# A change to a kernel

A Trainium2 kernel in raw Bass. Each change is traced through the code before it is run; then its result is given, and at the end why.

## The inputs

From the reference program:

~~~python
kernel_name = 'mk_hybrid_d1_jaxref_r4_4eb8dd'
~~~

The reference program's inputs, by name, type and shape:

~~~text
L0_attn_a_x: float32 [4, 1024, 256]
L0_attn_a_Wq: float32 [256, 256]
L0_attn_a_Wk: float32 [256, 256]
L0_attn_a_Wv: float32 [256, 256]
L0_attn_a_Wo: float32 [256, 256]
L0_attn_b_w_qkv: float32 [768, 256]
L0_attn_b_w_fc: float32 [256, 256]
L0_attn_b_b_fc: float32 [256]
L0_attn_b_gamma: float32 [256]
L0_attn_b_beta: float32 [256]
L0_ffn_norm_scale: float32 [256]
L0_ffn_gate_w: float32 [256, 8]
L0_ffn_gate_b: float32 [8]
L0_ffn_mlp1_w: float32 [8, 256, 1024]
L0_ffn_mlp1_b: float32 [8, 1024]
L0_ffn_mlp2_w: float32 [8, 512, 256]
L0_ffn_mlp2_b: float32 [8, 256]
~~~

## The kernel

This version passes the check below. Parts that the changes do not touch are left out, as marked.

~~~python
from contextlib import ExitStack
import concourse.bass as bass
from concourse import mybir
F32 = mybir.dt.float32
BF16 = mybir.dt.bfloat16
I32 = mybir.dt.int32
ALU = mybir.AluOpType
ACT = mybir.ActivationFunctionType
AX = mybir.AxisListType
P = 128
B, S, D = 4, 1024, 256
T = B * S
NT = T // P
KD = D // P
EPS = 1e-5
H, DK = 16, 16
HG = 4
U = B * H // HG
QB = S // P
PAD = 32
NEG = -1e30
Q_PART = (0, 0, 0, 1, 1, 2)
K_PART = (0, 1, 2, 0, 1, 0)
Q_RUNS = ((0, 0, 3), (3, 1, 2), (5, 2, 1))
ROWS = len(Q_PART) * DK
MROWS = 3
E, I = 8, 512
KI = I // P
LIMIT, ALPHA = 7.0, 1.702
MT = 2 * T // P + E
SLOTS = MT * P
def paired(eng, count, body, lead=1):
    pairs = count // 2
    for i in range(lead):
        for s in range(2):
            body(2 * i + s, s, i == 0, i == pairs - 1)
    if pairs > lead + 1:
        with eng.Fori(lead, pairs - 1, 1) as i:
            for s in range(2):
                body(2 * i + s, s, False, False)
    for s in range(2):
        body(count - 2 + s, s, False, True)
# ... lines 43 to 50 left out
class Mem:
    def __init__(self, nc, ctx, tag="", spent=None, whole=None):
        self.nc, self.ctx, self.tag, self.spent, self.whole = nc, ctx, tag, spent, whole
    def sb(self, name, shape, dt=F32):
        return self.ctx.enter_context(self.nc.sbuf_tensor(self.tag + name, shape, dt))
    def ps(self, name, shape, dt=F32):
        return self.ctx.enter_context(self.nc.psum_tensor(self.tag + name, shape, dt))
    def sem(self, name):
        s = self.ctx.enter_context(self.nc.semaphore(self.tag + name))
        if self.spent is not None:
            assert s.num not in [t.num for t in self.spent], "a spent semaphore is used again"
            self.spent.append(s)
        return s
    def pool_dma_sem(self, name):
        return self.whole.enter_context(self.nc.semaphore(self.tag + name))
def project_qkv(nc, mem, g, x_dram, qk_dram, v_dram):
# ... lines 67 to 73 left out
    part = mem.sb("part", [P, 2, 3, 512], BF16)
# ... lines 75 to 80 left out
    w_in = mem.sem("w_in")
    x_in = [mem.sem(f"x_in{s}") for s in range(2)]
    stats_done, mv_done, std_done, rstd_done = (mem.sem(s) for s in ("stats_d", "mv_d", "std_d", "rstd_d"))
# ... lines 84 to 89 left out
    with nc.Block() as block:
# ... lines 91 to 129 left out
        def _(pool):
            pool.memset(vpad[:, :, :, :, DK:PAD], 0.0).then_inc(pad_done, 1)
            pool.wait_ge(pad_done, 1)
            pool.memset(vpad[:, :, :, :, DK:DK + 1], 1.0).then_inc(pad_done, 1)
            def step(c, s, first, last):
                for m in range(4):
                    slot = m % 2
                    pool.wait_ge(mid_done, 4 * c + m + 1)
                    pool.tensor_tensor(part[:, slot, 2], rest[:, slot], part[:, slot, 1],
                                       ALU.subtract).then_inc(lo_done, 1)
            paired(pool, CH, step)
        @block.scalar
        def _(act):
            def root(c, s):
                act.wait_ge(mv_done, c + 1)
                act.activation(std[:, s, :], mv[:, s, :, 1], ACT.Sqrt, bias=g["eps"][:, :]).then_inc(std_done, 1)
            root(0, 0)
            def step(c, s, first, last):
                act.wait_ge(t_done, c + 1)
                act.copy(nT[:, s, 1, :], p_t[:, 1, :]).then_inc(nT1_done, 1)
                for m in range(4):
# ... lines 151 to 154 left out
                    act.copy(part[:, slot, 0], p_qk[:, slot, :]).then_inc(hi_done, 1)
                    act.wait_ge(rest_done, 4 * c + m + 1)
                    act.copy(part[:, slot, 1], rest[:, slot]).then_inc(mid_done, 1)
# ... lines 158 to 167 left out
        def _(dve):
            def statistics(c, s):
                for t in range(4):
                    last = dve.bn_stats(stats[:, t, :], tile_of(g["X"], c * 4 + t))
# ... lines 172 to 176 left out
            def inverse(c, s):
                dve.wait_ge(std_done, c + 1)
# ... lines 179 to 182 left out
                    last = dve.tensor_scalar(n[:, s, t, :], tile_of(g["X"], c * 4 + t), mv[:, s, t, 0:1],
                                             rstd[:, s, t:t + 1], ALU.subtract, ALU.mult)
# ... lines 185 to 191 left out
            def step(c, s, first, last):
# ... lines 193 to 199 left out
                for m in range(4):
# ... lines 201 to 206 left out
                    dve.tensor_tensor(rest[:, slot], p_qk[:, slot, :], part[:, slot, 0],
                                      ALU.subtract).then_inc(rest_done, 1)
# ... lines 209 to 223 left out
        def _(pe):
            pe.wait_ge(w_in, 48)
# ... lines 226 to 253 left out
def sn_items():
# ... lines 255 to 267 left out
                items.append(([(h, qb, 512, w, j * w) for j, h in enumerate(hs)], hs, w, qb + 4))
            else:
                for h in hs:
                    items.append(([(h, qb, 512, w, 0)], (h,), w, qb + 4))
# ... lines 272 to 278 stand in the diff
    steps = [(kb, h) for kb in range(4) for h in range(HG)] + [(kb, h) for kb in range(4, QB) for h in (0, 2)]
    NS = len(steps)
    ends = [max(i for i, st in enumerate(steps) if st[0] == kb) + 1 for kb in range(QB)]
    LOADS = 16 * 2 * len(Q_RUNS)
    Kst = mem.sb("Kst", [P, 3, HG, S], BF16)
# ... lines 284 to 294 left out
    p_mT = p_sn[0:MROWS * HG * QB, MT_ITEM % 2, :].bitcast(BF16)[:, 4 * P:5 * P]
    kq_in, v_in, m_in, ones_done = (mem.sem(s) for s in ("kq_in", "v_in", "m_in", "ones_d"))
    sn_done, sn_read, mx_step, mp_done = (mem.sem(s) for s in ("sn_d", "sn_r", "mx_step", "mp_d"))
    mr_done, mT_done = (mem.sem(s) for s in ("mr_d", "mT_d"))
# ... lines 299 to 304 stand in the diff
        @block.sync
        def _(sp):
            def load(u, s):
                for c, r, n in Q_RUNS:
                    k_part = qk_dram[1, bass.ds(u, 1), 0:n * DK, :, :].rearrange("u p h t -> p (u h t)")
                    q_part = qk_dram[0, bass.ds(u, 1), r * DK:(r + 1) * DK, :, :].rearrange("u d h t -> u d (h t)")
                    sp.dma_start(Kst[c * DK:(c + n) * DK, s, :, :].rearrange("p h t -> p (h t)"), k_part
# ... lines 312 to 314 left out
            def load_v(u, s):
                sp.dma_start(Vst[:, s], v_dram[bass.ds(u, 1), :, :].rearrange("u (k p) d -> p (u k) d", p=P)
# ... lines 317 to 329 left out
            def step(u, s):
                if not (isinstance(u, int) and u >= U - 2):
                    if is_first(u):
                        sp.wait_ge(kq_in, LOADS * 2)
                    else:
                        sp.wait_ge(st_done, NS * u)
                    sp.nop(nofuse=True)
# ... lines 337 to 339 left out
                    sp.nop(nofuse=True)
                    sp.wait_ge(v_in, 16 * (u + 2))
                    sp.nop(nofuse=True)
# ... lines 343 to 352 stand in the diff
                    diag = Pt[:, kb % 2, :, kb * P:(kb + 1) * P]
                    pool.nop(nofuse=True)
                    pool.affine_select(out=diag, in_=diag, compare_op=ALU.is_ge, fill=0.0, base=0,
                                       pattern=[[0, HG], [1, P]], channel_multiplier=-1).then_inc(mask_done, 1)
# ... lines 357 to 362 stand in the diff
                    act.wait_ge(o_out[c], 16 * u)
                act.copy(OT[:, c, :], p_o[:, c, :]).then_inc(o_copied[c], 1)
            def store(u, c):
                act.wait_ge(o_copied[c], u + 1)
                act.dma_start(o_dram[bass.ds(u, 1), :, c * 512:(c + 1) * 512].rearrange("u p t -> (u p) t"),
                              OT[:, c, :]).then_inc(o_out[c], 16)
            def step(u, s, first, last):
                for i, (kb, h) in enumerate(steps):
                    act.wait_ge(st_done, NS * u + i + 1)
# ... lines 372 to 395 left out
        def _(dve):
# ... lines 397 to 399 left out
            def maxima(u, s):
                for k, (_, hs, w, place) in enumerate(items):
                    dve.wait_ge(sn_done, NI * u + k + 1)
                    dve.tensor_reduce(mx[:, hs[0]:hs[-1] + 1, place],
                                      p_sn[:, k % 2, 0:w * len(hs)].rearrange("p (h w) -> p h w", w=w),
                                      AX.X, ALU.max).then_inc(sn_read, 1)
# ... lines 406 to 410 left out
                dve.tensor_scalar(mpart[:, 0], mx[:, :, 0:8], -1.0, None, ALU.mult).then_inc(mx_step, 1)
                dve.wait_ge(mx_step, 4 * u + 2)
                dve.scalar_tensor_tensor(out=mrest[:, :, :], in0=mx[:, :, 0:8], scalar=-1.0, in1=mpart[:, 0],
                                         op0=ALU.mult, op1=ALU.subtract).then_inc(mx_step, 1)
                dve.wait_ge(mx_step, 4 * u + 3)
# ... lines 416 to 421 stand in the diff
        def _(pe):
            def scores_by_query(u, s, k):
                segments, hs, w, place = items[k]
# ... lines 425 to 445 left out
            def scores_by_key(u, s, i):
# ... lines 447 to 457 left out
                mm.then_inc(st_done, 1)
# ... lines 459 to 474 left out
            for i, (kb, h) in enumerate(steps):
                work.append(("scores", i, None, (QB - kb) * (1 if kb < 4 else 2)))
                if i + 1 == ends[0]:
                    work += [("values", QB - 1, c, HG * 1) for c in range(1, 2)]
# ... lines 479 to 489 stand in the diff
                left = U - 1 - u if isinstance(u, int) else U
                count = NI if left >= 2 else NI - AHEAD if left == 1 else 0
                for kind, i, c, cost in work:
# ... lines 493 to 499 left out
                    while done < min(count, NI * spent // total):
# ... lines 501 to 511 left out
def tile_of(t, j):
    return t[:, bass.ds(j, 1), :].rearrange("p a d -> p (a d)")
def project_out(nc, mem, g, o_dram):
    W = HG * P
# ... lines 516 to 520 left out
    p_r = mem.ps("p_r", [P, 2, W])
    p_t = mem.ps("p_t", [P, 2, 512])
    p_x = mem.ps("p_x", [P, 2, 512])
    w_in = mem.sem("w_in")
    o_in = [mem.sem(f"o_in{s}") for s in range(2)]
    rows_done, rec_done, on_done, onT_done, t_done, px_done, x_done, st_done = (
        mem.sem(s) for s in ("rows_d", "rec_d", "on_d", "onT_d", "t_d", "px_d", "x_d", "st_d"))
    with nc.Block() as block:
        @block.sync
        def _(sp):
            sp.dma_start(wo[:, :, :], g["WoT"].rearrange("(k p) n -> p k n", p=P)).then_inc(w_in, 16)
            def step(j, s, first, last):
                if not first:
# ... lines 534 to 548 stand in the diff
                                   start=(k == 0), stop=(k == KD - 1))
                mm.then_inc(px_done, 1)
            def step(j, s, first, last):
                pe.wait_ge(o_in[s], 8 * (j - s) + 16)
                if not first:
                    pe.wait_ge(on_done, j - 1)
                for u in range(HG):
# ... lines 556 to 564 stand in the diff
                act.wait_ge(t_done, j + 1)
                act.copy(OnT[:, s, :], p_t[:, s, 0:D]).then_inc(onT_done, 1)
            paired(act, NT, step)
        @block.vector
        def _(dve):
            def add(j, s):
                dve.wait_ge(px_done, j + 1)
# ... lines 572 to 593 stand in the diff
            for j in range(NT):
                dve.bn_aggr(g["mv"][:, j, :], g["st6"][:, j, :])
def route(nc, mem, g, xs_dram):
# ... lines 597 to 601 left out
    inv = mem.sb("inv", [P, 2, NT])
    srep = mem.sb("srep", [P, D])
    gw = mem.sb("gw", [P, KD, E])
# ... lines 605 to 619 left out
    c_in, chain, roots, n_done, t_done, added, tp_done, tT_done, l_done = (
        mem.sem(s) for s in ("c_in", "chain", "roots", "n_d", "t_d", "added", "tp_d", "tT_d", "l_d"))
    diff_done, exp_done, picks_done, counts_done, slots_done = (
        mem.sem(s) for s in ("diff_d", "exp_d", "picks_d", "cnt_d", "slots_d"))
    kept = mem.sem("kept")
    scattered = mem.pool_dma_sem("scattered")
    with nc.Block() as block:
        @block.sync
        def _(sp):
            sp.dma_start(srep[:, :], g["scale"].partition_broadcast(P)).then_inc(c_in, 16)
            sp.dma_start(gb[:, :], g["gate_b"].partition_broadcast(P)).then_inc(c_in, 16)
            sp.dma_start(gw[:, :, :], g["gate_w"].rearrange("(k p) e -> p k e", p=P)).then_inc(c_in, 16)
        @block.scalar
        def _(act):
            for r in range(2):
                act.wait_ge(chain, 1 if r == 0 else 4)
                act.activation(root[:, r, :], var1[:, :], ACT.Sqrt, bias=g["eps"][:, :]).then_inc(roots, 1)
            def step(j, s, first, last):
                act.wait_ge(tp_done, j + 1)
                act.copy(tT[:, s, :], p_t[:, s, 0:D]).then_inc(tT_done, 1)
                act.wait_ge(t_done, j + 1)
                act.copy(tile_of(g["R"], j), t[:, s, :]).then_inc(kept, 1)
            paired(act, NT, step)
            act.wait_ge(diff_done, 1)
            act.activation(diff[:, 1, :], diff[:, 0, :], ACT.Exp).then_inc(exp_done, 1)
        @block.vector
        def _(dve):
            count = [0]
            def link(ins):
                count[0] += 1
                ins.then_inc(chain, 1)
                dve.wait_ge(chain, count[0])
# ... lines 652 to 658 left out
            dve.wait_ge(c_in, 48)
            def step(j, s, first, last):
# ... lines 661 to 664 left out
                dve.tensor_scalar(n[:, s, :], tile_of(g["X"], j), g["mv"][:, bass.ds(j, 1), 0],
                                  inv[:, 0, bass.ds(j, 1)], ALU.subtract, ALU.mult).then_inc(n_done, 1)
                dve.wait_ge(n_done, j + 1)
                dve.scalar_tensor_tensor(out=t[:, s, :], in0=n[:, s, :], scalar=inv[:, 1, bass.ds(j, 1)],
                                         in1=srep[:, :], op0=ALU.mult, op1=ALU.mult).then_inc(t_done, 1)
# ... lines 670 to 684 left out
            dve.tensor_tensor(diff[:, 0, :], best[:, 1, :], best[:, 0, :], ALU.subtract).then_inc(diff_done, 1)
            dve.tensor_tensor(picks[:, :, :], oh[0][:, :, :].rearrange("p i e -> p e i"),
                              oh[1][:, :, :].rearrange("p i e -> p e i"), ALU.add).then_inc(picks_done, 1)
# ... lines 688 to 717 left out
        def _(pe):
            pe.wait_ge(c_in, 48)
# ... lines 720 to 742 left out
        def _(pool):
            def step(j, s, first, last):
                pool.wait_ge(t_done, j + 1)
                x = tile_of(g["X"], j)
                pool.tensor_tensor(x, x, n[:, s, :], ALU.add).then_inc(added, 1)
            paired(pool, NT, step)
            pool.wait_ge(slots_done, 2)
            pool.wait_ge(kept, NT)
            for i in range(NT):
                for r in range(2):
                    pool.indirect_dma_start(out=xs_dram, out_offset=bass.IndirectOffsetOnAxis(
                        ap=g["slot"][:, r, i:i + 1], axis=0), in_=g["R"][:, i, :], in_offset=None
                    ).then_inc(scattered, 16)
            pool.wait_ge(scattered, 32 * NT)
def experts(nc, mem, g, xs_dram, ys_dram):
# ... lines 758 to 770 left out
    xs_in = [mem.sem(f"xs_in{s}") for s in range(2)]
    y_out = [mem.sem(f"y_out{s}") for s in range(2)]
    tp_done, tT_done, g_done, l_done, glu_done, sig_done, lin_done, prod_done, hid_done, hp_done, hT_done, py_done, y_done = (
        mem.sem(s) for s in ("tp_d", "tT_d", "g_d", "l_d", "glu_d", "sig_d", "lin_d", "prod_d", "hid_d", "hp_d",
                             "hT_d", "py_d", "y_d"))
    with nc.Block() as block:
        @block.sync
        def _(sp):
            def store(j, s):
                sp.wait_ge(y_done, j + 1)
                sp.dma_start(ys_dram[bass.ds(j * P, P), :], y[:, s, :]).then_inc(y_out[s], 16)
            def step(j, s, first, last):
                if not (isinstance(j, int) and j < 2):
                    sp.wait_ge(tp_done, j - 1)
                sp.dma_start(xs[:, s, :], xs_dram[bass.ds(j * P, P), :]).then_inc(xs_in[s], 16)
                if not (isinstance(j, int) and j < 4):
                    store(j - 4, s)
            paired(sp, MT, step, 2)
            for t in range(MT - 4, MT):
                store(t, t % 2)
            for s in range(2):
# ... lines 792 to 798 stand in the diff
                    pe.wait_ge(tT_done, j)
                for k in range(KD):
                    mm = pe.transpose(p_t[:, k * P:(k + 1) * P], xs[:, s, k * P:(k + 1) * P], g["ident"][:, :])
                mm.then_inc(tp_done, 1)
            def up(j, s, e, half, bank, done, read, first):
                if not first:
                    pe.wait_ge(read, j - 1)
                cols = slice(half * I, (half + 1) * I)
                for k in range(KD):
                    pe.matmul(bank[:, s, :], tT[:, s, k * P:(k + 1) * P],
                              g["w1"][:, bass.ds(e, 1), k, cols].rearrange("p a n -> p (a n)"), start=(k == 0), stop=False)
                pe.matmul(bank[:, s, :], g["pick_e"][:, bass.ds(e, 1), :].rearrange("p a n -> p (a n)"),
                          g["b1"][:, cols], start=False, stop=True).then_inc(done, 1)
# ... lines 812 to 818 left out
            def down(j, s, first):
# ... lines 820 to 826 left out
                pe.matmul(p_y[:, 0:D], g["pick_e"][:, bass.ds(e, 1), :].rearrange("p a n -> p (a n)"),
                          g["b2"][:, :], start=False, stop=True).then_inc(py_done, 1)
# ... lines 829 to 873 left out
        def _(dve):
            def step(j, s, first, last):
                dve.wait_ge(g_done, j + 1)
                dve.tensor_scalar(glu[:, s, :], p_g[:, s, :], LIMIT, None, ALU.min).then_inc(glu_done, 1)
                dve.wait_ge(l_done, j + 1)
                dve.tensor_scalar(lin[:, s, :], p_l[:, s, :], LIMIT, -LIMIT, ALU.min, ALU.max).then_inc(lin_done, 1)
                dve.wait_ge(lin_done, j + 1)
                dve.scalar_tensor_tensor(out=lin[:, s, :], in0=lin[:, s, :], scalar=1.0, in1=glu[:, s, :],
                                         op0=ALU.add, op1=ALU.mult).then_inc(prod_done, 1)
                dve.wait_ge(prod_done, j + 1)
                dve.wait_ge(sig_done, j + 1)
                if not first:
                    dve.wait_ge(hp_done, j - 1)
                dve.tensor_tensor(hid[:, s, :], lin[:, s, :], sig[:, s, :], ALU.mult).then_inc(hid_done, 1)
            paired(dve, MT, step)
def combine(nc, mem, g, ys_dram, out=None):
    RING = 4
    got = mem.sb("got", [P, RING, 2, D])
    st6 = mem.sb("st6", [P, 2, 6])
    y_in = [mem.pool_dma_sem(f"y_in{r}") for r in range(RING)]
    half_done, x_done, st_done, stored = (mem.sem(s) for s in ("half_d", "x_d", "st_d", "stored"))
    with nc.Block() as block:
        @block.gpsimd
        def _(pool):
            for i in range(NT):
                if i >= RING:
                    pool.wait_ge(x_done, i - RING + 1)
                for r in range(2):
                    pool.indirect_dma_start(out=got[:, i % RING, r, :], out_offset=None, in_=ys_dram,
                                            in_offset=bass.IndirectOffsetOnAxis(ap=g["slot"][:, r, i:i + 1], axis=0)
                                            ).then_inc(y_in[i % RING], 16)
        @block.vector
        def _(dve):
            for i in range(NT):
                x = g["X"][:, i, :]
                dve.wait_ge(y_in[i % RING], 32 * (i // RING + 1))
                dve.scalar_tensor_tensor(out=x, in0=got[:, i % RING, 0, :], scalar=g["w"][:, 0, i:i + 1], in1=x,
                                         op0=ALU.mult, op1=ALU.add).then_inc(half_done, 1)
                dve.wait_ge(half_done, i + 1)
                dve.scalar_tensor_tensor(out=x, in0=got[:, i % RING, 1, :], scalar=g["w"][:, 1, i:i + 1], in1=x,
                                         op0=ALU.mult, op1=ALU.add).then_inc(x_done, 1)
                if out is None:
                    dve.wait_ge(x_done, i + 1)
                    dve.bn_stats(st6[:, i % 2, :], x).then_inc(st_done, 1)
                    dve.wait_ge(st_done, i + 1)
                    dve.bn_aggr(g["mv"][:, i, :], st6[:, i % 2, :])
        if out is not None:
            @block.sync
            def _(sp):
                for c in range(NT // 4):
                    sp.wait_ge(x_done, 4 * c + 4)
                    sp.dma_start(out[c * 512:(c + 1) * 512, :].rearrange("(t p) d -> p t d", p=P),
                                 g["X"][:, 4 * c:4 * c + 4, :]).then_inc(stored, 16)
                sp.wait_ge(stored, 16 * (NT // 4))
def attend_b(nc, mem, g, spent):
    SCALE = D ** -0.5
    before = list(spent)
# ... lines 931 to 935 left out
    inv = mem.sb("inv", [P, NT])
# ... lines 937 to 949 left out
    c_in, ww_done, ww_read, std_done, inv_done, n_done, nb_done, all_done = (
        mem.sem(s) for s in ("c_in", "ww_d", "ww_r", "std_d", "inv_d", "n_d", "nb_d", "all_d"))
# ... lines 952 to 954 left out
    s_done, m_done, nm_done, e_done, r_done, t_done, h_done, st_done = (
        mem.sem(s) for s in ("s_d", "m_d", "nm_d", "e_d", "r_d", "t_d", "h_d", "st_d"))
# ... lines 957 to 962 left out
    with nc.Block() as block:
        @block.sync
        def _(sp):
            w = g["w_qkv"].rearrange("(m k p) d -> k p m d", m=3, p=P)
            for k in range(KD):
                sp.dma_start(wn[k], w[k]).then_inc(c_in, 16)
                sp.dma_start(wfT[:, k, 0:D], g["w_fcT"][k * P:(k + 1) * P, :]).then_inc(c_in, 16)
            sp.dma_start(bias[:, :], g["b_fc"].partition_broadcast(P)).then_inc(c_in, 16)
            for s in before:
                sp.sem_clear(s)
        @block.gpsimd
        def _(pool):
            pool.wait_ge(c_in, 80)
            def body(b, first):
                pool.wait_ge(n_done, b + 1)
                pool.wait_ge(w_done, IT * b + 4)
                for t in range(QB):
                    last = pool.tensor_tensor(n[:, t, :], n[:, t, :], bias[:, :], ALU.add)
                last.then_inc(nb_done, 1)
            batches(pool, body)
        @block.scalar
        def _(act):
            act.activation(std[:, :], g["mv"][:, :, 1], ACT.Sqrt, bias=g["eps"][:, :]).then_inc(std_done, 1)
            def body(b, first):
                for i in range(0, IT, 2):
                    act.wait_ge(w_done, IT * b + i + 1)
                    act.copy(target(i), p_w[:, 0, :]).then_inc(w_read[0], 1)
                for q in range(QB):
                    s = q % 2
                    if not (first and q < 2):
                        act.wait_ge(t_done, QB * b + q - 1)
                    act.wait_ge(nm_done, QB * b + q + 1)
                    scores = p_s[:, s].rearrange("p a b -> p (a b)")
                    act.activation(scores, scores, ACT.Exp, scale=SCALE, bias=small[:, s, 1:2],
                                   accum_out=small[:, s, 2:3]).then_inc(e_done, 1)
            batches(act, body)
        @block.vector
        def _(dve):
            dve.wait_ge(std_done, 1)
            dve.reciprocal(inv[:, :], std[:, :]).then_inc(inv_done, 1)
# ... lines 1003 to 1006 left out
            dve.wait_ge(inv_done, 1)
            def body(b, first):
# ... lines 1009 to 1012 left out
                    last = dve.tensor_scalar(n[:, t, :], tile_of(g["X"], j), g["mv"][:, bass.ds(j, 1), 0],
                                             inv[:, bass.ds(j, 1)], ALU.subtract, ALU.mult)
# ... lines 1015 to 1020 left out
                dve.tensor_reduce(nsum[:, :], nT[:, :, :], AX.X, ALU.add).then_inc(ns_done, 1)
                dve.wait_ge(ns_done, b + 1)
                dve.tensor_copy(nsum_rep[:, :, :], nsum[:, :].unsqueeze(2).to_broadcast([P, KD, P])).then_inc(rep_done, 1)
                def maximum(q):
# ... lines 1025 to 1028 left out
                    dve.tensor_scalar(small[:, s, 1:2], small[:, s, 0:1], -SCALE, None, ALU.mult).then_inc(nm_done, 1)
                def result(q):
# ... lines 1031 to 1035 left out
                    dve.tensor_tensor(small[:, s, 4:5], small[:, s, 2:3], small[:, s, 3:4], ALU.mult).then_inc(t_done, 1)
                    dve.wait_ge(t_done, j + 1)
                    dve.scalar_tensor_tensor(out=tile_of(g["R"], j), in0=vsum[:, :], scalar=small[:, s, 4:5],
                                             in1=n[:, q, :], op0=ALU.mult, op1=ALU.add).then_inc(h_done, 1)
                def statistics(q):
                    dve.bn_stats(tile_of(g["st6"], b * QB + q), tile_of(g["R"], b * QB + q)).then_inc(st_done, 1)
# ... lines 1042 to 1063 left out
            dve.wait_ge(st_done, (QB - 1) * B)
# ... lines 1065 to 1067 left out
        def _(pe):
            pe.wait_ge(c_in, 80)
# ... lines 1070 to 1079 left out
            def body(b, first):
# ... lines 1081 to 1100 left out
                for q in range(QB):
                    if not (first and q < 2):
                        pe.wait_ge(e_done, QB * b + q - 1)
                    for half in range(2):
                        for k in range(KD):
                            mm = pe.matmul(p_s[:, q % 2, half, :], gT[:, k, q * P:(q + 1) * P],
                                           nT[:, k, half * 512:(half + 1) * 512], start=(k == 0), stop=(k == KD - 1))
                    mm.then_inc(s_done, 1)
                    if q == 0:
# ... lines 1110 to 1112 left out
                        for k in range(KD):
                            mm = pe.matmul(p_v[:, 0:D], nsum_rep[:, k, :], Nw[:, k, :], start=(k == 0), stop=(k == KD - 1))
                        mm.then_inc(pv_done, 1)
            batches(pe, body)
def add_b(nc, mem, g):
    a = mem.sb("a", [P, 2, D])
    std = mem.sb("std", [P, NT])
# ... lines 1120 to 1127 stand in the diff
            sp.dma_start(gam[:, :], g["gamma"].partition_broadcast(P)).then_inc(c_in, 16)
            sp.dma_start(bet[:, :], g["beta"].partition_broadcast(P)).then_inc(c_in, 16)
        @block.scalar
        def _(act):
            act.activation(std[:, :], g["mv2"][:, :, 1], ACT.Sqrt, bias=g["eps"][:, :]).then_inc(std_done, 1)
        @block.gpsimd
        def _(pool):
            pool.wait_ge(c_in, 32)
# ... lines 1136 to 1159 stand in the diff
                    finish(j - 1, 1 - s)
            paired(dve, NT, step)
            finish(NT - 1, 1)
            dve.wait_ge(x_done, NT)
            for j in range(NT - 2, NT):
                last = dve.bn_stats(g["st6"][:, j, :], g["X"][:, j, :])
            last.then_inc(st_done, 1)
# ... lines 1167 to 1173 stand in the diff
    g["before"] = mem.sb("before", [P, P], BF16)
    g["onesb"] = mem.sb("onesb", [P, P], BF16)
    g["ones"] = mem.sb("ones", [P, E * NT])
    g["eps"] = mem.sb("eps", [P, 1])
    g["rev"] = mem.sb("rev", [P, E])
    g["tile_starts"] = mem.sb("tile_starts", [P, NT])
    g["tile_no"] = mem.sb("tile_no", [P, MT])
    set_done, = (mem.sem(s) for s in ("set_d",))
    g["zeroed"] = mem.sem("zeroed")
    zeros = g["R"]
    with nc.Block() as block:
        @block.gpsimd
        def _(pool):
            pool.memset(zeros[:, 0:8, :], 0.0).then_inc(set_done, 1)
            for name, value in (("ident", 0.0), ("identb", 0.0), ("maskb", 0.0), ("before", 1.0), ("onesb", 1.0),
                                ("ones", 1.0), ("eps", EPS)):
                pool.memset(g[name][:, :], value).then_inc(set_done, 1)
            pool.wait_ge(set_done, 8)
            for name in ("ident", "identb"):
                pool.affine_select(out=g[name][:, :], in_=g[name][:, :], compare_op=ALU.not_equal, fill=1.0, base=0,
                                   pattern=[[-1, P]], channel_multiplier=1)
            pool.affine_select(out=g["maskb"][:, :], in_=g["maskb"][:, :], compare_op=ALU.is_ge, fill=NEG, base=0,
                               pattern=[[-1, P]], channel_multiplier=1)
            pool.affine_select(out=g["before"][:, :], in_=g["before"][:, :], compare_op=ALU.is_gt, fill=0.0, base=0,
                               pattern=[[1, P]], channel_multiplier=-1)
# ... lines 1199 to 1275 stand in the diff
    v_dram = nc.dram_tensor("v_padded", [U, S, HG * PAD], F32).ap()
    o_dram = nc.dram_tensor("o_rows", [U, P, S], F32).ap()
    xs_dram = nc.dram_tensor("slot_rows", [SLOTS, D], F32).ap()
    ys_dram = nc.dram_tensor("slot_results", [SLOTS, D], F32).ap()
    with ExitStack() as whole:
        keep = Mem(nc, whole)
        g["X"] = keep.sb("X", [P, NT, D])
        g["R"] = keep.sb("R", [P, NT, D])
        g["st6"] = keep.sb("st6", [P, NT, 6])
        g["mv"] = keep.sb("mv_all", [P, NT, 2])
        g["mv2"] = keep.sb("mv2_all", [P, NT, 2])
# ... lines 1287 to 1301 stand in the diff
        phase(route, "r1_", xs_dram)
        phase(experts, "e1_", xs_dram, ys_dram)
        if stop == 2:
            return phase(combine, "c1_", ys_dram, out=out)
        phase(combine, "c1_", ys_dram)
        phase(attend_b, "b_", spent)
        phase(add_b, "ab_")
        if stop == 3:
            return save(nc, keep, g, out)
        phase(route, "r2_", xs_dram)
        phase(experts, "e2_", xs_dram, ys_dram)
        phase(combine, "c2_", ys_dram, out=out)
def save(nc, mem, g, out):
    stored = mem.sem("dbg_stored")
    with nc.Block() as block:
        @block.sync
        def _(sp):
            sp.dma_start(out.rearrange("(t p) d -> p t d", p=P), g["X"][:, :, :]).then_inc(stored, 16)
            sp.wait_ge(stored, 16)
def laid_out(inputs):
# ... lines 1322 to 1327 left out
    b1 = v["ffn_mlp1_b"]
# ... lines 1329 to 1349 left out
~~~

## The check

Each version is built for the chip and then run in the instruction-level simulator with its race detector on. The run must end, and the outputs must be finite and agree with the reference within bounds. A version can fail by a data race, a semaphore race, a deadlock, NaN or inf, wrong values, a read of memory that it has not written, or a refusal by the build. The simulator fills memory that was never written with NaN and refuses most reads of bytes that still belong to an earlier tile.

## Change 1, to the kernel above

~~~diff
--- before.py
+++ after.py
@@ -272,7 +272,55 @@
     narrow = next(i for i, it in enumerate(items) if i > 2 and len(it[0]) * it[2] <= 2 * P)
     items.insert(MT_ITEM, items.pop(narrow))
     return items
-def attend_a(nc, mem, g, qk_dram, v_dram, o_dram):
+def expert_biases(mem, g):
+    W = 2 * I + D
+    raw = mem.sb("raw", [P, W])
+    hi = mem.sb("hi", [P, W], BF16)
+    mid = mem.sb("mid", [P, W], BF16)
+    part = mem.sb("part", [P, 3])
+    zero, b_in, sel, chain = (mem.sem(s) for s in ("zero", "b_in", "sel", "chain"))
+    def clear(dve):
+        dve.memset(raw[:, :], 0.0).then_inc(zero, 1)
+    def load_biases(act):
+        act.wait_ge(zero, 1)
+        for m in range(3):
+            act.dma_start(raw[m * E:(m + 1) * E, 0:2 * I], g["mlp1_b"]).then_inc(b_in, 16)
+            act.dma_start(raw[m * E:(m + 1) * E, 2 * I:W], g["mlp2_b"]).then_inc(b_in, 16)
+    def select_experts(pool):
+        pool.memset(part[:, :], 1.0).then_inc(sel, 1)
+        pool.memset(g["pick_e"][:, :, :], 0.0).then_inc(sel, 1)
+        pool.wait_ge(sel, 2)
+        pool.affine_select(out=part[:, :], in_=part[:, :], compare_op=ALU.is_ge, fill=0.0, base=0,
+                           pattern=[[-E, 3]], channel_multiplier=1).then_inc(sel, 1)
+        pool.wait_ge(sel, 3)
+        pool.affine_select(out=part[:, :], in_=part[:, :], compare_op=ALU.is_ge, fill=0.0, base=E - 1,
+                           pattern=[[E, 3]], channel_multiplier=-1).then_inc(sel, 1)
+        for m in range(3):
+            pool.affine_select(out=g["pick_e"][:, :, :], in_=g["pick_e"][:, :, :], compare_op=ALU.not_equal,
+                               fill=1.0, base=-m * E, pattern=[[-1, E], [0, P]], channel_multiplier=1
+                               ).then_inc(sel, 1)
+            pool.wait_ge(sel, 5 + m)
+    def split(dve):
+        count = [0]
+        def link(ins):
+            count[0] += 1
+            ins.then_inc(chain, 1)
+            dve.wait_ge(chain, count[0])
+        dve.wait_ge(b_in, 96)
+        dve.wait_ge(sel, 4)
+        link(dve.tensor_copy(hi[:, :], raw[:, :]))
+        link(dve.tensor_tensor(raw[:, :], raw[:, :], hi[:, :], ALU.subtract))
+        link(dve.tensor_copy(mid[:, :], raw[:, :]))
+        link(dve.tensor_tensor(raw[:, :], raw[:, :], mid[:, :], ALU.subtract))
+        link(dve.tensor_scalar(raw[:, :], raw[:, :], part[:, 2:3], None, ALU.mult))
+        link(dve.scalar_tensor_tensor(out=raw[:, :], in0=mid[:, :], scalar=part[:, 1:2], in1=raw[:, :],
+                                      op0=ALU.mult, op1=ALU.add))
+        link(dve.scalar_tensor_tensor(out=raw[:, :], in0=hi[:, :], scalar=part[:, 0:1], in1=raw[:, :],
+                                      op0=ALU.mult, op1=ALU.add))
+        link(dve.tensor_copy(g["b1"][:, :], raw[:, 0:2 * I]))
+        link(dve.tensor_copy(g["b2"][:, :], raw[:, 2 * I:W]))
+    return clear, load_biases, select_experts, split
+def attend_a(nc, mem, g, qk_dram, v_dram, o_dram, xs_dram):
     items = sn_items()
     NI = len(items)
     AHEAD = 14
@@ -299,6 +347,7 @@
     st_done, exp_done, mask_done, pv_done = (mem.sem(s) for s in ("st_d", "exp_d", "mask_d", "pv_d"))
     o_copied = [mem.sem(f"o_c{c}") for c in range(2)]
     o_out = [mem.sem(f"o_out{c}") for c in range(2)]
+    clear, load_biases, select_experts, split = expert_biases(mem, g)
     def is_first(u):
         return isinstance(u, int) and u == 0
     with nc.Block() as block:
@@ -343,10 +392,15 @@
                     load_v(u + 2, (s + 2) % 3)
                 if not (isinstance(u, int) and u == U - 1):
                     max_rows(u + 1, (s + 1) % 3)
+                if isinstance(u, int) and u < 2:
+                    for i in range(u, MT // 8, 2):
+                        sp.dma_start(xs_dram[i * 8 * P:(i + 1) * 8 * P, :].rearrange("(p t) d -> p t d", p=P),
+                                     g["R"][:, 0:8, :]).then_inc(g["zeroed"], 16)
             rotating(sp, step)
+            sp.wait_ge(g["zeroed"], 16 * (MT // 8))
         @block.gpsimd
         def _(pool):
-            pool.memset(Kst[ROWS:P, :, :, :], 1.0).then_inc(ones_done, 1)
+            select_experts(pool)
             def step(u, s, first, last):
                 for kb in range(QB):
                     pool.wait_ge(exp_done, NS * u + ends[kb])
@@ -357,6 +411,7 @@
             paired(pool, U, step)
         @block.scalar
         def _(act):
+            load_biases(act)
             def copy_out(u, c):
                 act.wait_ge(pv_done, QB * u + (4 if c == 0 else QB))
                 if not (isinstance(u, int) and u == 0):
@@ -416,6 +471,9 @@
                 dve.tensor_copy(mpart[:, 1], mrest[:, :, :]).then_inc(mx_step, 1)
                 dve.wait_ge(mx_step, 4 * u + 4)
                 dve.tensor_tensor(mpart[:, 2], mrest[:, :, :], mpart[:, 1], ALU.subtract).then_inc(mp_done, 1)
+            clear(dve)
+            dve.memset(Kst[ROWS:P, :, :, :], 1.0).then_inc(ones_done, 1)
+            split(dve)
             rotating(dve, maxima)
             maxima_row(U - 1)
         @block.tensor
@@ -479,11 +537,11 @@
                 elif i + 1 in ends:
                     work += [("values", kb - 1, c, HG * (4 - max(kb - 1 - 4 * c, 0))) for c in range((kb - 1) // 4, 2)]
             total = sum(w[-1] for w in work)
-            pe.wait_ge(ones_done, 1)
             for k in range(NI):
                 scores_by_query(0, 0, k)
             for k in range(AHEAD):
                 scores_by_query(1, 1, k)
+            pe.wait_ge(ones_done, 1)
             def step(u, s):
                 pe.wait_ge(m_in, 48 * (u + 1))
                 done = spent = 0
@@ -534,15 +592,24 @@
                     sp.wait_ge(rows_done, j - 1)
                 src = o_dram[bass.ds((j // QB) * HG, HG), :, bass.ds((j % QB) * P, P)]
                 sp.dma_start(Ot[:, s], src.rearrange("u p t -> p u t")).then_inc(o_in[s], 16)
+                if s == 1:
+                    e, k = j // (NT // E), (j // 2) % 2
+                    sp.dma_start(g["w1"][:, bass.ds(e, 1), bass.ds(k, 1), :].rearrange("p e k n -> p (e k n)"),
+                                 g["mlp1"][bass.ds(e, 1), bass.ds(k * P, P), :].rearrange("e p n -> p (e n)")
+                                 ).then_inc(g["w_in"], 16)
+                    sp.dma_start(g["w2"][:, bass.ds(e, 1), bass.ds(2 * k, 2), :].rearrange("p e k n -> p (e k) n"),
+                                 g["mlp2"][bass.ds(e, 1), bass.ds(2 * k * P, 2 * P), :]
+                                 .rearrange("e (k p) n -> p (e k) n", p=P)).then_inc(g["w_in"], 16)
             paired(sp, NT, step)
         @block.tensor
         def _(pe):
             pe.wait_ge(w_in, 16)
-            def finish(j, s, first):
+            def turn(j, s):
                 pe.wait_ge(on_done, j + 1)
                 for k in range(KD):
                     mm = pe.transpose(p_t[:, s, k * P:(k + 1) * P], On[:, s, k * P:(k + 1) * P], g["ident"][:, :])
                 mm.then_inc(t_done, 1)
+            def multiply(j, s):
                 pe.wait_ge(onT_done, j + 1)
                 for k in range(KD):
                     mm = pe.matmul(p_x[:, s, 0:D], OnT[:, s, k * P:(k + 1) * P], wo[:, k, :],
@@ -556,9 +623,13 @@
                     mm = pe.transpose(p_r[:, s, u * P:(u + 1) * P], Ot[:, s, u, :], g["ident"][:, :])
                 mm.then_inc(rows_done, 1)
                 if not (first and s == 0):
-                    finish(j - 1, 1 - s, first)
+                    turn(j - 1, 1 - s)
+                if not first:
+                    multiply(j - 2, s)
             paired(pe, NT, step)
-            finish(NT - 1, 1, False)
+            turn(NT - 1, 1)
+            for t in range(NT - 2, NT):
+                multiply(t, t % 2)
         @block.scalar
         def _(act):
             def step(j, s, first, last):
@@ -572,22 +643,23 @@
                 x = tile_of(g["X"], j)
                 dve.tensor_tensor(x, p_x[:, s, 0:D], x, ALU.add).then_inc(x_done, 1)
             def step(j, s, first, last):
-                if not first:
-                    dve.wait_ge(x_done, j - 1)
                 dve.wait_ge(rows_done, j + 1)
                 rows = p_r[:, s, :].rearrange("p (h c) -> p h c", c=PAD)
                 dve.reciprocal(rec[:, s, :], rows[:, :, DK]).then_inc(rec_done, 1)
-                if not first:
-                    dve.bn_stats(tile_of(g["st6"], j - 2), tile_of(g["X"], j - 2))
                 dve.wait_ge(rec_done, j + 1)
                 dve.tensor_tensor(On[:, s, :].rearrange("p (h d) -> p h d", d=DK), rows[:, :, 0:DK],
                                   rec[:, s, :].unsqueeze(2).to_broadcast([P, H, DK]), ALU.mult).then_inc(on_done, 1)
-                if not (first and s == 0):
-                    add(j - 1, 1 - s)
-            paired(dve, NT, step)
+                if not (isinstance(j, int) and j < 3):
+                    dve.wait_ge(x_done, j - 2)
+                    dve.nop(nofuse=True)
+                    dve.bn_stats(tile_of(g["st6"], j - 3), tile_of(g["X"], j - 3))
+                if not first:
+                    add(j - 2, s)
+            paired(dve, NT, step, 2)
+            add(NT - 2, 0)
             add(NT - 1, 1)
             dve.wait_ge(x_done, NT)
-            for j in range(NT - 2, NT):
+            for j in range(NT - 3, NT):
                 last = dve.bn_stats(g["st6"][:, j, :], g["X"][:, j, :])
             last.then_inc(st_done, 1)
             dve.wait_ge(st_done, 1)
@@ -792,7 +864,7 @@
                 sp.wait_ge(y_out[s], 16 * MT // 2)
         @block.tensor
         def _(pe):
-            pe.wait_ge(g["w_in"], 2 * 16 * E)
+            pe.wait_ge(g["w_in"], 2 * 16 * NT // 2)
             def rows(j, s, first):
                 pe.wait_ge(xs_in[s], 8 * (j - s) + 16)
                 if not first:
@@ -1120,8 +1192,8 @@
     inv = mem.sb("inv", [P, NT])
     gam = mem.sb("gam", [P, D])
     bet = mem.sb("bet", [P, D])
-    c_in, std_done, inv_done, a_done, scaled, shifted, x_done, st_done = (
-        mem.sem(s) for s in ("c_in", "std_d", "inv_d", "a_d", "scaled", "shifted", "x_d", "st_d"))
+    c_in, std_done, inv_done, a_done, shifted, x_done, st_done = (
+        mem.sem(s) for s in ("c_in", "std_d", "inv_d", "a_d", "shifted", "x_d", "st_d"))
     with nc.Block() as block:
         @block.sync
         def _(sp):
@@ -1136,24 +1208,24 @@
             def step(j, s, first, last):
                 x = tile_of(g["X"], j)
                 pool.tensor_tensor(x, x, bet[:, :], ALU.add).then_inc(shifted, 1)
-                pool.wait_ge(a_done, j + 1)
-                pool.tensor_tensor(a[:, s, :], a[:, s, :], gam[:, :], ALU.mult).then_inc(scaled, 1)
             paired(pool, NT, step)
         @block.vector
         def _(dve):
             dve.wait_ge(std_done, 1)
             dve.reciprocal(inv[:, :], std[:, :]).then_inc(inv_done, 1)
             dve.wait_ge(inv_done, 1)
+            dve.wait_ge(c_in, 32)
             def finish(j, s):
                 x = tile_of(g["X"], j)
-                dve.wait_ge(scaled, j + 1)
+                dve.wait_ge(a_done, j + 1)
                 dve.wait_ge(shifted, j + 1)
-                dve.tensor_tensor(x, x, a[:, s, :], ALU.add).then_inc(x_done, 1)
+                dve.scalar_tensor_tensor(out=x, in0=a[:, s, :], scalar=inv[:, bass.ds(j, 1)], in1=x,
+                                         op0=ALU.mult, op1=ALU.add).then_inc(x_done, 1)
             def step(j, s, first, last):
                 if not first:
                     dve.wait_ge(x_done, j - 1)
-                dve.tensor_scalar(a[:, s, :], tile_of(g["R"], j), g["mv2"][:, bass.ds(j, 1), 0], inv[:, bass.ds(j, 1)],
-                                  ALU.subtract, ALU.mult).then_inc(a_done, 1)
+                dve.scalar_tensor_tensor(out=a[:, s, :], in0=tile_of(g["R"], j), scalar=g["mv2"][:, bass.ds(j, 1), 0],
+                                         in1=gam[:, :], op0=ALU.subtract, op1=ALU.mult).then_inc(a_done, 1)
                 if not first:
                     dve.bn_stats(tile_of(g["st6"], j - 2), tile_of(g["X"], j - 2))
                 if not (first and s == 0):
@@ -1167,7 +1239,7 @@
             dve.wait_ge(st_done, 1)
             for j in range(NT):
                 dve.bn_aggr(g["mv"][:, j, :], g["st6"][:, j, :])
-def constants(nc, mem, g, xs_dram):
+def constants(nc, mem, g):
     g["ident"] = mem.sb("ident", [P, P])
     g["identb"] = mem.sb("identb", [P, P], BF16)
     g["maskb"] = mem.sb("maskb", [P, P], BF16)
@@ -1199,77 +1271,6 @@
             for name, base, step, count in (("rev", E, -1, E), ("tile_starts", 0, P, NT), ("tile_no", 0, 1, MT)):
                 pool.iota(g[name][:, :], pattern=[[step, count]], base=base, channel_multiplier=0,
                           allow_small_or_imprecise_dtypes=True)
-        @block.sync
-        def _(sp):
-            sp.wait_ge(set_done, 1)
-            for i in range(MT // 8):
-                sp.dma_start(xs_dram[i * 8 * P:(i + 1) * 8 * P, :].rearrange("(p t) d -> p t d", p=P), zeros[:, 0:8, :]
-                             ).then_inc(g["zeroed"], 16)
-            sp.wait_ge(g["zeroed"], 16 * (MT // 8))
-def expert_weights(nc, mem, g):
-    g["w1"] = mem.sb("w1", [P, E, KD, 2 * I])
-    g["w2"] = mem.sb("w2", [P, E, KI, D])
-    g["b1"] = mem.sb("b1", [P, 2 * I], BF16)
-    g["b2"] = mem.sb("b2", [P, D], BF16)
-    g["pick_e"] = mem.sb("pick_e", [P, E, P], BF16)
-    g["w_in"] = mem.sem("w_in")
-def split_biases(nc, mem, g):
-    W = 2 * I + D
-    raw = mem.sb("raw", [P, W])
-    hi = mem.sb("hi", [P, W], BF16)
-    mid = mem.sb("mid", [P, W], BF16)
-    r = mem.sb("r", [P, W])
-    out = mem.sb("out", [P, W])
-    part = mem.sb("part", [P, 3])
-    zero, b_in, sel, chain = (mem.sem(s) for s in ("zero", "b_in", "sel", "chain"))
-    with nc.Block() as block:
-        @block.sync
-        def _(sp):
-            for e in range(E):
-                sp.dma_start(g["w1"][:, e], g["mlp1"][e].rearrange("(k p) n -> p k n", p=P)).then_inc(g["w_in"], 16)
-                sp.dma_start(g["w2"][:, e], g["mlp2"][e].rearrange("(k p) n -> p k n", p=P)).then_inc(g["w_in"], 16)
-        @block.scalar
-        def _(act):
-            act.wait_ge(zero, 1)
-            for m in range(3):
-                act.dma_start(raw[m * E:(m + 1) * E, 0:2 * I], g["mlp1_b"]).then_inc(b_in, 16)
-                act.dma_start(raw[m * E:(m + 1) * E, 2 * I:W], g["mlp2_b"]).then_inc(b_in, 16)
-        @block.gpsimd
-        def _(pool):
-            pool.memset(raw[:, :], 0.0).then_inc(zero, 1)
-            pool.memset(part[:, :], 1.0).then_inc(sel, 1)
-            pool.memset(g["pick_e"][:, :, :], 0.0).then_inc(sel, 1)
-            pool.wait_ge(sel, 2)
-            pool.affine_select(out=part[:, :], in_=part[:, :], compare_op=ALU.is_ge, fill=0.0, base=0,
-                               pattern=[[-E, 3]], channel_multiplier=1).then_inc(sel, 1)
-            pool.wait_ge(sel, 3)
-            pool.affine_select(out=part[:, :], in_=part[:, :], compare_op=ALU.is_ge, fill=0.0, base=E - 1,
-                               pattern=[[E, 3]], channel_multiplier=-1).then_inc(sel, 1)
-            for m in range(3):
-                pool.affine_select(out=g["pick_e"][:, :, :], in_=g["pick_e"][:, :, :], compare_op=ALU.not_equal,
-                                   fill=1.0, base=-m * E, pattern=[[-1, E], [0, P]], channel_multiplier=1
-                                   ).then_inc(sel, 1)
-                pool.wait_ge(sel, 5 + m)
-        @block.vector
-        def _(dve):
-            count = [0]
-            def link(ins):
-                count[0] += 1
-                ins.then_inc(chain, 1)
-                dve.wait_ge(chain, count[0])
-            dve.wait_ge(b_in, 96)
-            dve.wait_ge(sel, 4)
-            link(dve.tensor_copy(hi[:, :], raw[:, :]))
-            link(dve.tensor_tensor(r[:, :], raw[:, :], hi[:, :], ALU.subtract))
-            link(dve.tensor_copy(mid[:, :], r[:, :]))
-            link(dve.tensor_tensor(r[:, :], r[:, :], mid[:, :], ALU.subtract))
-            link(dve.tensor_scalar(out[:, :], hi[:, :], part[:, 0:1], None, ALU.mult))
-            link(dve.scalar_tensor_tensor(out=out[:, :], in0=mid[:, :], scalar=part[:, 1:2], in1=out[:, :],
-                                          op0=ALU.mult, op1=ALU.add))
-            link(dve.scalar_tensor_tensor(out=out[:, :], in0=r[:, :], scalar=part[:, 2:3], in1=out[:, :],
-                                          op0=ALU.mult, op1=ALU.add))
-            link(dve.tensor_copy(g["b1"][:, :], out[:, 0:2 * I]))
-            link(dve.tensor_copy(g["b2"][:, :], out[:, 2 * I:W]))
 def program(nc, a, out, stop=99):
     g = dict(a)
     qk_dram = nc.dram_tensor("qk_parts", [2, U, 3 * DK, HG, S], BF16).ap()
@@ -1287,15 +1288,19 @@
         g["w"] = keep.sb("w", [P, 2, NT])
         g["slot"] = keep.sb("slot", [P, 2, NT], I32)
         g["expert"] = keep.sb("expert", [P, MT], I32)
-        constants(nc, keep, g, xs_dram)
+        g["b1"] = keep.sb("b1", [P, 2 * I], BF16)
+        g["b2"] = keep.sb("b2", [P, D], BF16)
+        g["pick_e"] = keep.sb("pick_e", [P, E, P], BF16)
+        g["w_in"] = keep.sem("w_in")
+        constants(nc, keep, g)
         spent = []
         def phase(f, tag, *args, **kw):
             with ExitStack() as own:
                 f(nc, Mem(nc, own, tag, spent, whole), g, *args, **kw)
         phase(project_qkv, "a1_", a["x"], qk_dram, v_dram)
-        phase(attend_a, "a2_", qk_dram, v_dram, o_dram)
-        expert_weights(nc, keep, g)
-        phase(split_biases, "sb_")
+        phase(attend_a, "a2_", qk_dram, v_dram, o_dram, xs_dram)
+        g["w1"] = keep.sb("w1", [P, E, KD, 2 * I])
+        g["w2"] = keep.sb("w2", [P, E, KI, D])
         phase(project_out, "a3_", o_dram)
         if stop == 1:
             return save(nc, keep, g, out)
~~~

### Trace

1. The hunks, in order.
 - `expert_biases` replaces `split_biases`: buffers `raw`, `hi`, `mid`, `part`; semaphores `zero`, `b_in`, `sel`, `chain`. The biases are now computed in place in `raw`.
 - `attend_a` gains `xs_dram`. SP zeroes it from `g["R"]`; Pool runs `select_experts`; ACT loads biases; DVE clears, memsets `Kst[ROWS:P]` and splits; PE's `ones_done` wait moves later.
 - `project_out` loads `w1`/`w2` inside SP's step. PE's `finish` becomes `turn` and `multiply`, with `multiply` two tiles behind. DVE's `add` is two behind, bn_stats three behind, lead 2.
 - `experts` waits `2 * 16 * NT // 2`.
 - `add_b` fuses gamma into DVE and drops `scaled`.
 - `constants` loses the zeroing DMA. `program` moves `b1`, `b2`, `pick_e`, `w_in` earlier and allocates `w1`, `w2` after attend_a.

2. Bias arithmetic. `raw` is zeroed by DVE (`zero`=1), and ACT waits for that before six DMAs into rows 0..23, giving `b_in` 96. Split: hi=bf16(raw); raw-=hi; mid=bf16(raw); raw-=mid; raw*=part2; raw+=mid*part1; raw+=hi*part0. This equals the old sum in another addition order. Rows each select one part, so the values are identical. Each link waits on `chain`. `part` comes from Pool: memset (1), memset pick_e (2), select (3), select (4). Can `sel` reach 4 without the second select? The m=0 select on `pick_e` is issued after it without a wait, so its increment might arrive first. Pool runs on one engine queue, which the Trainium skill (PSUM page) gives as strict FIFO, and the old code had the same sequence; the increments come from one engine. DVE's wait at 4 therefore follows the fourth. Values hold.

3. `pick_e` is in `keep` and is allocated before `constants`. It was formerly read only in experts, and it is now written in attend_a, whose Block ends before. `b1`, `b2` likewise.

4. `Kst[ROWS:P]`: `ROWS` is 96, so partitions 96..127 are memset by DVE. PE formerly waited `ones_done` before `scores_by_query`. Does scores_by_query read `Kst` rows 96 up? The items' body at lines 425 to 445 is left out. `MROWS = 3` rows carry the negated maxima and the ones in Kst multiply them; those maxima come from the query scores, so the by-query matmul must contract only the first `ROWS`. It cannot use the maxima, since it yields them. By-key scores run inside `step` after the wait. The deciding operand lines are left out, yet the dependence is consistent.

5. Deadlock on DVE order: DVE clears, memsets, then split waits `b_in` 96 and `sel` 4. ACT's DMAs wait only on `zero`; Pool's `sel` needs nothing. PE's prologue fills two `p_sn` slots and stalls on `sn_read` until DVE reaches `maxima`; DVE does after split. No cycle.

6. Zeroing. `g["R"]` is written by Pool's memset in `constants` with `set_done`; that block waits for 8 on Pool, and the block end orders later phases. Is R written between? project_qkv lists X, stats; `g["R"]` is used in route and later. Step u=0 issues i=0,2,4,6,8; MT = 2*4096/128+8 = 72, MT//8 = 9, so u=1 issues 1,3,5,7. Nine DMAs, 144, and the final wait is `16 * 9`. `rotating` must pass integer u for 0 and 1; its body is left out (lines 43 to 50). If u=0 and u=1 are peeled as integers the count is met; `is_first(u)` tests integer 0, and slots of three suggest a leading group of peeled steps. U is 16: with three slots, the natural form peels u=0 and then loops in threes, with 15 left for 5 groups, or peels a group of three. With U-2 and U-1 needing integers at the end and U=16, the likely shape is a leading peel, a loop, and a tail. If only u=0 were an integer, 5 DMAs would give 80 against 144 and SP would hang. That is unseen.
 The old code cleared by spent semaphores: `zeroed` is made with `keep`, not spent.

7. `project_out` weight loading. Pairs run with s=1 at j=1,3,...,31. NT//E = 4, e = j//4, k = (j//2)%2. j=1: e=0,k=0; j=3: e=0,k=1; j=5: e=1,k=0; j=31: e=7,k=1. With j a loop expression 2*i+s, `j // 4` and `% 2` must be supported; existing code uses `(j // QB)` and `(j % QB)` on such values. Each loads one `w1` k block of 128 rows and two `w2` blocks (KI=4: 2k, 2k+1). Two DMAs times 16 trips times 16 = 512. The wait is `2*16*32//2` = 512. The count agrees.
 Shape: destination `w1[:, ds(e,1), ds(k,1), :]` rearranged to `p (e k n)`, 128 by 1024, source 128 by 1024. Fine. `w2` destination is p, 2, 256; source `(k p) n -> p (e k) n` with 256 rows gives the same.

8. Space: `w1` is 8*2*1024*4 = 64 KiB and `w2` 8*4*256*4 = 32 KiB, both after attend_a as before. New in attend_a: b1 2 KiB, b2 0.5 KiB, pick_e 8*128*2 = 2 KiB, raw 5 KiB, hi and mid 2.5 KiB each, about 14.5 KiB. attend_a's resident total: X 32, R 32 KiB, Kst 3*4*1024*2 = 24 KiB, Qst alike 24 KiB perhaps; Vst 3 slots of 8*128 elements; Pt 2*4*1024*4 = 32 KiB. Under 208 KiB by these, though some buffers are unseen.

9. PE in `project_out`. Step j: transposes into p_r[s], turn(j-1), multiply(j-2). `p_t[s]` of turn(j-1) was last read by ACT's copy of j-3; PE waited `onT_done` j-2 in multiply(j-3) during step j-1, before. `OnT[s]` overwritten by ACT for tile j while multiply(j-2) reads: ACT waits `t_done` j+1, from turn(j) in step j+1, issued after multiply(j-2) in step j. PE matmuls complete in order, so closed. `p_x[s]`: multiply(j-2) overwrites the bank read by add(j-4). Which PE wait covers it? PE waits `on_done` j-1 at step start (tile j-2) and `on_done` j in turn(j-1), i.e. On of tile j-1. DVE issues add(j-4) in step j-2 after on(j-2), and before on(j-1) in step j-1. `on_done` j follows add(j-4) on the DVE FIFO. Closed.
 `On[s]`: DVE writes tile j while turn(j-2) reads; turn(j-2) ran in PE step j-1 before... DVE step j waits `rows_done` j+1 whose increment lies in step j after turn(j-2). Closed.
 p_r[s] overwritten at j: needs `on_done` j-1. Closed.

10. DVE stats: lead 2, so integer j 0..3 in the prologue; `j < 3` is skipped, j=3 waits `x_done` 1 and takes tile 0. j=31 takes tile 28; tail takes 29..31 after `x_done` 32. All tiles once. add(j-2,s) at step j>=2 waits `px_done` j-1, produced by multiply(j-2) in PE step j; that needs onT j-1 from turn(j-2) of step j-1. No cycle: PE step j's turn(j-1) needs on_done j, from DVE step j-1, whose add(j-3) needs PE step j-1. Closed. `first` with lead 2 is i==0 only: right for j<2. Step j=2 in the DVE is not first and calls add(0). PE with lead 1: j=2,3 in the loop. Good.

11. `add_b`. `a[s]` = (R-mean)*gam, then x = a*inv + x. Algebra matches. Pool adds bet only. Reuse of `a[s]` is guarded by `x_done` j-1. DVE waits `c_in` 32 before gam. finish waits `a_done` j. `inv` waited. Closed.

12. Semaphore removal: `scaled` gone from names and uses. `attend_a` adds four spent semaphores; `before` clears them in attend_b with no further waits. Likely within the 256 on the core, of which some are reserved.

13. Ranking: nothing shown fails. The riskiest new access is multiply(j-2) into `p_x[s]`, closed by `on_done` in turn; the left-out `rotating` peel and scores operands remain minor risks. A pass is forecast.

Verdict before the run: it passes the check (chance of passing: 77 in 100).

### Result

The version failed with a data race.

~~~text
PsumBankConflict: PSUM bank conflict (core 0): PE WRITE(a3_p_x) and the earlier DVE READ(a3_p_x) both use PSUM bank 5, partitions 0-31, and nothing orders them: the earlier instruction is DVE instruction #1022 and engine PE is only synchronized with DVE instructions through #1020.
Prior Instruction I-5965 : DVE TensorTensor wait:S[a3_px_d]>=30 out=[dt.float32@X_set+7424:[[8192, 128], [1, 256]]] in=[dt.float32@a3_p_x_set+512:[[1024, 128], [1, 256]], dt.float32@X_set+7424:[[8192, 128], [1, 256]]] op=AluOpType.add  update:S[a3_x_d]++1
Current Instruction I-5827 :  PE Matmult wait:S[a3_onT_d]>=32 out=[dt.float32@a3_p_x_set+512:[[1024, 128], [1, 256]]] in=[dt.float32@a3_wo_set:[[512, 128], [1, 256]], dt.float32@a3_OnT_set+256:[[512, 128], [1, 128]]] start_tensor_calc=True stop_tensor_calc=False tile_size=(128, 128) tile_position=(0, 0) 
~~~

## Trying a fix

PE's matmul into slot 1 of `a3_p_x` waits for `a3_onT_d` 32, so it is `multiply(31, 1)` in the tail. DVE's read waits for `a3_px_d` 30: it is `add(29, 1)`. In DVE step 31 the multiply that gives `on_done` 32 comes first, then `bn_stats`, then `add(29, 1)`. PE's `turn(31, 1)` waits only for `on_done` 32. In step j that bound suffices, because `on_done` j comes one DVE step after `add(j - 4, s)`. For tile 31 the last `on_done` precedes the add, and the new order set this off. A repair has to supply a PE wait for `x_done` 30. The tail is the only printed place that lacks the order; tile 30 is covered, but the loop form serves both.

~~~diff
--- before.py
+++ after.py
@@ -630,4 +630,5 @@
             turn(NT - 1, 1)
             for t in range(NT - 2, NT):
+                pe.wait_ge(x_done, t - 1)
                 multiply(t, t % 2)
         @block.scalar
~~~

`x_done` t - 1 counts the adds of tiles 0 to t - 2, so the last reader of the bank has finished before each tail multiply. No cycle arises: `add(29, 1)` needs `px_done` 30, which PE's step 31 has already issued. Later increments come from the same DVE queue, after the counted ones. The rest of `project_out` and `add_b` traces clean; a fault in a later phase that this one hid is the remaining risk. Chance of passing: 87 in 100.

The patched version passed the check.

The run confirms that the wait on `x_done` orders the tail's write after the read, and the later phases pass as well; the patched version was not run on a chip. The patch cures the fault. For tile 30 its wait for 29 adds no order, since `on_done` 32 already follows `add(28, 0)`. It keeps the whole change; the overlap of `multiply(31, 1)` with `add(29, 1)` that it removes is the fault itself. The try says that a repair has to supply a PE wait for `x_done` 30, which is too strict: ACT's copy of tile 31 could wait for `x_done` 30 instead, since `multiply(31, 1)` waits for that copy through `onT_done` 32.

## Why change 1 failed

A wait covers what DVE issued up to the counted increment and nothing that follows it; the code's order and the message both show this. `onT_done` comes from ACT, whose copy does not wait for the add either.

Before the change, DVE's `add(j - 1, 1 - s)` put tile 29's add in step 30, ahead of tile 31's `On` multiply, so the wait for `on_done` in `finish` was enough.

A chip is exposed too: an overwrite before the read, or by the Trainium skill's PSUM page a `PSUM_COLLISION`. Whether timing makes them meet is not run.

The trace in hindsight. Step 9 went wrong. It proved `p_x` for the loop only: "`on_done` j follows add(j-4) on the DVE FIFO. Closed." That holds where `multiply(j-2)` follows `turn(j-1)`. The tail was not run by hand. By the loop's pattern `multiply(31, 1)` would follow a turn of tile 32, which does not exist; it follows `turn(31, 1)`, one `on_done` too early. DVE's printed step, which issues the `On` multiply before `add(j - 2, s)`, would have shown it.

Step 13 repeated the false closure, naming the right access with a line that does not cover it in the tail.

Step 12 is also loose: the four semaphores in `attend_a` are moved from `split_biases`, so the count of spent ones does not grow by them; the removal of `scaled` lowers it.

To carry over. When a software pipeline is deepened by a stage, run the peeled tail by hand for each reused slot, in PSUM or in SBUF: a wait inside the loop that covers the previous reader may be missing once the next stage's call no longer precedes the write.
